# A change to a kernel

A Trainium2 kernel in raw Bass. Each change is traced through the code before it is run; then its result is given, and at the end why.

## The inputs

From the reference program:

~~~python
kernel_name = 'mk_decoder_preln_d1_seqx_r8_8abb14'
~~~

The reference program's inputs, by name, type and shape:

~~~text
x: float32 [64, 64, 128]
ctx_1024: float32 [64, 64, 128]
L0_attn_Wq: float32 [128, 128]
L0_attn_Wk: float32 [128, 32]
L0_attn_Wv: float32 [128, 32]
L0_attn_Wo: float32 [128, 128]
L0_xattn_Wq: float32 [16, 128, 64]
L0_xattn_Wk: float32 [16, 128, 64]
L0_xattn_Wv: float32 [16, 128, 64]
L0_xattn_Wo: float32 [1024, 128]
L0_ffn_Wg: float32 [128, 8]
L0_ffn_bg: float32 [8]
L0_ffn_W1: float32 [8, 128, 512]
L0_ffn_b1: float32 [8, 512]
L0_ffn_W2: float32 [8, 512, 128]
L0_ffn_b2: float32 [8, 128]
~~~

## The kernel

This version passes the check below. Parts that the changes do not touch are left out, as marked.

~~~python
import concourse.bass as bass
from concourse import mybir
from contextlib import ExitStack
FP32 = mybir.dt.float32
FP32R = mybir.dt.float32r
BF16 = mybir.dt.bfloat16
ALU = mybir.AluOpType
ACT = mybir.ActivationFunctionType
AX = mybir.AxisListType
P = 128
BATCH, SEQ, D = 64, 64, 128
STEP = 4
TOK = STEP * SEQ
TPS = TOK // P
STEPS = BATCH // STEP
TILES = BATCH * SEQ // P
EPS = 1e-5
X_PARTS = [0, 1, 2, 3]
H2, HD2 = 16, 64
HALF = H2 // 2
VW = HD2 + 1
H1, G1, HD1 = 16, 4, 8
HG = H1 // G1
MAX_ROW, ALIBI_ROW = 96, 100
E, HID = 8, 512
CH = HID // P
TOPK = 2
ROWS = 2 * P
REGION = BATCH * SEQ + ROWS
RUNS = (TOPK * BATCH * SEQ + E * (ROWS - 1)) // ROWS
FULL = BATCH * SEQ // ROWS
META = D
WIDTH = D + 2
def live(i, n):
    return not isinstance(i, int) or 0 <= i < n
def wait(eng, sem, value):
    if not isinstance(value, int) or value > 0:
        eng.wait_ge(sem, value)
def cap(count, n):
    return min(count, n) if isinstance(count, int) else count
def pipeline(eng, first, last, body, ahead=2, behind=2, steps=STEPS, unroll=2):
    lo = -(-behind // unroll) * unroll
    hi = (steps - ahead) // unroll * unroll
    for s in range(first, lo):
        body(s, s % unroll)
    with eng.Fori(lo // unroll, hi // unroll) as turn:
        for n in range(unroll):
            body(unroll * turn + n, n)
    for s in range(hi, last):
        body(s, s % unroll)
# ... lines 51 to 65 left out
        self.rows = f32r("ca_rows", 2, HALF * SEQ)
# ... lines 67 to 77 left out
def self_attention(nc, x_sb, x_dram, x_loaded, later, w, sem, sb, pb):
    f32 = lambda name, *shape: sb(name, [P, *shape], FP32)
    f32r = lambda name, *shape: sb(name, [P, *shape], FP32R)
    wq_raw, wk_raw = f32("sa_wq_raw", HG * P), f32("sa_wk_raw", G1 * P)
    wq_hi, wq_lo = f32r("sa_wq_hi", HG, P), f32r("sa_wq_lo", HG, P)
    wk_hi, wk_lo = f32r("sa_wk_hi", G1, P), f32r("sa_wk_lo", G1, P)
    wv, wo = f32("sa_wv", P), f32("sa_wo", P)
    ident, ones_gd = later.ident, f32("sa_ones", 2, 32)
    q_rows, k_rows = f32("sa_q_rows", STEP * HG * SEQ), f32("sa_k_rows", STEP * G1 * SEQ)
    half, eps = f32("sa_half", TPS), f32("sa_eps", TPS)
    zeros = f32("sa_zeros", STEP * HG * SEQ)
# ... lines 89 to 92 left out
    q_st = f32r("sa_q_st", 2, STEP, HG, SEQ)
    k_st = f32r("sa_k_st", 2, STEP, G1, SEQ)
    v_bd = f32("sa_v_bd", 2, STEP, 96)
    z = f32("sa_z", 2, 2, P)
# ... lines 97 to 102 left out
    ps_pv = [pb("ps_pv0"), pb("ps_pv1")]
    s_wload = sem("sa_weights_loaded")
    s_prep = sem("sa_weights_split")
    s_zero = sem("sa_zeroed")
    s_stats, s_aggr = sem("sa_stats_done"), sem("sa_mean_var_done")
    s_vare, s_rstd, s_xn = sem("sa_var_eps_done"), sem("sa_rstd_done"), sem("sa_xn_done")
    s_T, s_V, s_proj = sem("sa_transposed"), sem("sa_v_product"), sem("sa_qk_product")
    s_xTf, s_xThi, s_xTlo = sem("sa_xT_copied"), sem("sa_xT_hi_done"), sem("sa_xT_lo_done")
# ... lines 111 to 116 left out
    s_out = [sem("sa_att_out_even"), sem("sa_att_out_odd")]
    moved = lambda s, par: 8 * (s - par) + 16
    by_batch, by_head = [], []
    for n in ("even", "odd"):
        scratch = nc.dram_tensor(f"sa_scratch_{n}", (HG, 32, STEP, SEQ), FP32).ap()
# ... lines 122 to 128 left out
    s_aprod, s_ascaled, s_asplit = sem("ca_a_product"), sem("ca_a_scaled"), sem("ca_a_split")
    s_split = sem("sa_qk_weights_split")
    s_qk, s_rest = sem("sa_qk_weights_loaded"), sem("sa_constant_rows")
    LOADS, LATER = 7, 17
    with nc.Block() as block:
        @block.sync
        def _(sp):
            for dst, src in ((wq_raw[:, :], w["sa_wq"]), (wk_raw[:, :], w["sa_wk"])):
                sp.dma_start(dst, src).then_inc(s_qk, 16)
            for dst, src in ((ident[:, :], w["ident"]), (z[:, :, :, :], w["sa_z"]),
                             (q_rows[MAX_ROW:P, :], w["sa_q_rows"][MAX_ROW:P, :]),
                             (k_rows[MAX_ROW:P, :], w["sa_k_rows"][MAX_ROW:P, :]), (wv[:, :], w["sa_wv"]),
                             (ones_gd[:, :, :], w["sa_ones"]), (wo[:, :], w["sa_wo"])):
                sp.dma_start(dst, src).then_inc(s_wload, 16)
            rest = slice(TPS * X_PARTS[-1], TILES)
            sp.dma_start(x_sb[:, rest, :], x_dram[:, rest, :]).then_inc(x_loaded[-1], 16)
            for dst, src in ((wqT[:, :, :], w["ca_wqT"]), (wkT[:, :, :], w["ca_wkT"]), (wv_raw[:, :], w["ca_wv"]),
                             (later.mask[:, :], w["ca_mask"]), (later.own[0:8, :, :], w["ca_own"]),
                             (pick_raw[:, :], w["ca_pick"]),
                             (later.wo[:, :, :], w["ca_wo"]), (later.wg[:, :], w["ff_wg"]),
                             (later.bg[:, :, :], w["ff_bg"]), (later.index[:, :], w["ff_index"]),
                             (later.dest[:, :, :], w["ff_dest"]), (later.starts[:, :], w["ff_starts"]),
                             (tri_raw[:, :], w["ff_tri"]), (later.thresholds[:, :, :], w["ff_thresholds"]),
                             (later.upto[:, :, :], w["ff_upto"]), (later.run_no[:, :], w["ff_run_no"]),
                             (later.pad[:, :, :], w["ff_pad"])):
                sp.dma_start(dst, src).then_inc(s_later, 16)
            def body(s, par):
                if live(s - 1, STEPS):
                    wait(sp, s_att, s)
                    for b in range(STEP):
                        sp.dma_start(by_batch[1 - par][:, :, b, :], att[32 * b:32 * b + 32, 1 - par, :, :])\
                          .then_inc(s_out[1 - par], 16)
                    wait(sp, s_out[1 - par], STEP * moved(s - 1, 1 - par))
                    sp.dma_start(attT[:, 1 - par, :], by_head[1 - par]).then_inc(s_move[1 - par], 16)
            pipeline(sp, 1, STEPS + 1, body)
        @block.gpsimd
        def _(pool):
            nc.gpsimd.memset(half[:, :], -0.5).then_inc(s_zero, 1)
            nc.gpsimd.memset(v_bd[:, :, :, :], 0.0).then_inc(s_zero, 1)
            nc.gpsimd.memset(eps[:, :], EPS).then_inc(s_zero, 1)
            nc.gpsimd.memset(zeros[:, :], 0.0).then_inc(s_zero, 1)
            pool.wait_ge(s_zero, 4)
            pool.wait_ge(s_wload, 16 * LOADS)
            for st, rows in ((q_st, q_rows), (k_st, k_rows)):
                nc.gpsimd.tensor_tensor(st[MAX_ROW:P, 1, :, :, :].rearrange("p b h q -> p (b h q)"), rows[MAX_ROW:P, :],
                                        zeros[MAX_ROW:P, :], ALU.add).then_inc(s_rest, 1)
            pool.wait_ge(s_rest, 2)
            def body(s, par):
                if live(s + 2, STEPS):
                    wait(pool, s_aggr, s + 3)
                    wait(pool, s_rstd, s + 2)
                    wait(pool, s_reset, s - 1)
                    nc.gpsimd.tensor_tensor(var_eps[:, :], mean_var[:, par, :, 1], eps[:, :], ALU.add).then_inc(s_vare, 1)
                    pool.wait_ge(s_vare, s + 3)
                    nc.gpsimd.tensor_tensor(rstd[:, par, :], var_eps[:, :], half[:, :], ALU.pow).then_inc(s_rstd, 1)
                if live(s - 1, STEPS) and live(s + 1, STEPS):
                    wait(pool, s_ST, STEP * s)
                    if live(s + 2, STEPS):
                        wait(pool, s_rstd, s + 3)
                    wait(pool, s_reset, s - 1)
                    nothing = zeros[MAX_ROW:ALIBI_ROW, :]
                    nc.gpsimd.tensor_tensor(q_st[MAX_ROW:ALIBI_ROW, 1 - par, :, :, :].rearrange("p b h q -> p (b h q)"),
                                            nothing, nothing, ALU.add).then_inc(s_reset, 1)
            pipeline(pool, -2, STEPS, body)
            pool.wait_ge(s_reset, STEPS - 2)
            nc.gpsimd.memset(later.v_bd[:, :, :, :, :, :], 0.0).then_inc(s_cleared, 1)
            nc.gpsimd.memset(later.rows[0:64, :, :].bitcast(FP32), 0.0).then_inc(s_cleared, 1)
            pool.wait_ge(s_cleared, 2)
            for b in range(2):
                nc.gpsimd.memset(later.v_bd[64 * b:64 * b + 64, :, :, :, b, HD2:VW], 1.0).then_inc(s_cleared, 1)
        @block.scalar
        def _(act):
            act.wait_ge(s_wload, 16 * LOADS)
            for st, rows in ((q_st, q_rows), (k_st, k_rows)):
                nc.scalar.copy(st[MAX_ROW:P, 0, :, :, :].rearrange("p b h q -> p (b h q)"),
                               rows[MAX_ROW:P, :]).then_inc(s_prep, 1)
            def high_part(s, par, b):
                wait(act, s_proj, STEP * (s + 1) + b + 1)
                if b == 0:
                    wait(act, s_ST, STEP * s)
                st = (q_st, k_st)[b // 2]
                dst = st[0:96, 1 - par, :, 2 * (b % 2):2 * (b % 2) + 2, :].rearrange("p b h q -> p h b q")
                nc.scalar.copy(dst, ps_proj[b % 2][0:96, :].rearrange("p (h b q) -> p h b q", h=2, b=STEP))\
                  .then_inc(s_hi, 1)
            def slot(s, par, b):
                n = STEP * s + b
                if live(n - 2, BATCH):
                    wait(act, s_ST, n - 1)
                    nc.scalar.activation(probs[:, b % 2, :, :].rearrange("p g n -> p (g n)"), ps_st[:, :],
                                         ACT.Exp).then_inc(s_exp, 1)
                if live(n - 1, BATCH):
                    buf = par if b else 1 - par
                    wait(act, s_Z, n)
                    nc.scalar.copy(q_st[MAX_ROW:P, buf, (b - 1) % STEP, :, :].rearrange("p h q -> p (h q)"),
                                   ps_z[MAX_ROW:P, 0:256]).then_inc(s_rows, 1)
                if live(s + 1, STEPS):
                    for unit in ((), (0, 1), (2,), (3,))[b]:
                        high_part(s, par, unit)
                if b == 1 and live(s + 1, STEPS):
                    wait(act, s_V, s + 2)
                    if isinstance(s, int) and s == -1:
                        act.wait_ge(s_zero, 4)
                    for g2 in range(2):
                        src = ps_t[64 * g2:64 * g2 + 64, :].rearrange("p (b r) -> p b r", b=STEP)[:, :, 0:32]
                        src = src.rearrange("p b (g c) -> p b g c", g=2)[:, :, :, HD1 * g2:HD1 * g2 + HD1]
                        dst = v_bd[64 * g2:64 * g2 + 64, 1 - par, :, :].rearrange("p b (g c) -> p b g c", g=2)
                        nc.scalar.copy(dst[:, :, :, HD1 * g2:HD1 * g2 + HD1], src).then_inc(s_vbd, 1)
                if b == 2 and live(s + 2, STEPS):
                    wait(act, s_T, s + 3)
                    nc.scalar.copy(xT[:, par, :], ps_t[:, 0:TOK]).then_inc(s_xTf, 1)
                    nc.scalar.copy(xT_hi[:, par, :], ps_t[:, 0:TOK]).then_inc(s_xThi, 1)
            def body(s, par):
                for b in range(STEP):
                    slot(s, par, b)
            pipeline(act, -2, STEPS + 1, body)
            act.wait_ge(s_later, 16 * LATER)
            nc.scalar.copy(later.wv_hi[:, :], wv_raw[:, :]).then_inc(s_conv, 1)
            for c in range(4):
                act.wait_ge(s_aprod, c + 1)
                wait(act, s_asplit, 2 * c)
                nc.scalar.mul(a_raw[:, :], ps_proj[c % 2][:, :], HD2 ** -0.5).then_inc(s_ascaled, 1)
            for dst, src in ((later.pick, pick_raw), (later.tri, tri_raw)):
                nc.scalar.copy(dst[:, :], src[:, :]).then_inc(s_conv, 1)
            for buf in range(2):
                nc.scalar.copy(later.rows[64:P, buf, :], later.mask[64:P, :]).then_inc(s_conv, 1)
        @block.vector
        def _(dve):
            dve.wait_ge(s_qk, 32)
            flat = lambda t: t[:, :, :].rearrange("p a n -> p (a n)")
            for n, (raw, hi, lo, scale) in enumerate(((wq_raw, wq_hi, wq_lo, HD1 ** -0.5), (wk_raw, wk_hi, wk_lo, 1.0))):
                nc.vector.tensor_scalar(raw[:, :], raw[:, :], scale, None, ALU.mult).then_inc(s_split, 1)
                dve.wait_ge(s_split, 3 * n + 1)
                nc.vector.tensor_copy(flat(hi), raw[:, :]).then_inc(s_split, 1)
                dve.wait_ge(s_split, 3 * n + 2)
                nc.vector.tensor_tensor(flat(lo), raw[:, :], flat(hi).bitcast(FP32), ALU.subtract).then_inc(s_split, 1)
            dve.wait_ge(s_wload, 16 * LOADS)
            def fold_weights():
                dve.wait_ge(s_conv, 1)
                dve.wait_ge(s_later, 16 * LATER)
                nc.vector.tensor_tensor(later.wv_lo[:, :], wv_raw[:, :], later.wv_hi[:, :].bitcast(FP32), ALU.subtract)
                nc.vector.memset(later.ones[:, :], 1.0)
                nc.vector.tensor_copy(later.filled[:, 0, :], later.starts[:, :])
                for c in range(4):
                    dve.wait_ge(s_ascaled, c + 1)
                    heads = lambda t: t[:, :, :].rearrange("p (a b) n -> p a b n", b=2)[:, 4 * (c // 2):4 * (c // 2) + 4, c % 2, :]
                    full = a_raw[:, :].rearrange("p (a n) -> p a n", a=4)
                    nc.vector.tensor_copy(heads(later.a_hi), full).then_inc(s_asplit, 1)
                    dve.wait_ge(s_asplit, 2 * c + 1)
                    nc.vector.tensor_tensor(heads(later.a_lo), full, heads(later.a_hi).bitcast(FP32), ALU.subtract)\
                        .then_inc(s_asplit, 1)
            def slot(s, par, b):
                n = STEP * s + b
                if b == 1 and live(s + 2, STEPS):
                    dve.wait_ge(s_stats, s + 3)
                def low_part(b):
                    st, rows, j = (q_st, k_st)[b // 2], (64, 32)[b // 2], b % 2
                    wait(dve, s_hi, STEP * (s + 1) + b + 1)
                    dst = st[rows:rows + 32, 1 - par, :, 2 * j:2 * j + 2, :].rearrange("p b h q -> p h b q")
                    nc.vector.tensor_tensor(dst, ps_proj[j][rows:rows + 32, :].rearrange("p (h b q) -> p h b q", h=2, b=STEP),
                                            dst.bitcast(FP32), ALU.subtract).then_inc(s_lo, 1)
                def maxima():
                    if live(n, BATCH):
                        wait(dve, s_S, n + 1)
                        nc.vector.tensor_reduce(z[:, b % 2, :, MAX_ROW:MAX_ROW + G1],
                                                ps_s[:, :].rearrange("p (a g k) -> p a g k", a=2, g=G1),
                                                axis=AX.X, op=ALU.max, negate=True).then_inc(s_max, 1)
                maxima()
                if b == 1 and live(s + 1, STEPS):
                    low_part(0)
                if b == 1 and live(s + 2, STEPS):
                    for t in range(TPS):
                        ins = nc.vector.bn_aggr(mean_var[:, par, t, :], stats[:, par, t, :])
                    ins.then_inc(s_aggr, 1)
                if b == 0 and live(s + 2, STEPS):
                    if isinstance(s, int) and s + 2 in X_PARTS:
                        dve.wait_ge(x_loaded[X_PARTS.index(s + 2)], 16)
                    for t in range(TPS):
                        ins = nc.vector.bn_stats(stats[:, par, t, :], x_sb[:, bass.ds(TPS * (s + 2) + t, 1), :].rearrange("p a n -> p (a n)"))
                    ins.then_inc(s_stats, 1)
                if b == 0 and live(s - 3, STEPS):
                    wait(dve, s_Wo, s - 2)
                    rows = x_sb[:, bass.ds(TPS * (s - 3), TPS), :]
                    nc.vector.tensor_tensor(rows, ps_t[:, 0:TOK].rearrange("p (t n) -> p t n", t=TPS), rows, ALU.add)\
                      .then_inc(s_res, 1)
                if b == 2 and live(s + 2, STEPS):
                    wait(dve, s_rstd, s + 3)
                    for t in range(TPS):
                        ins = nc.vector.tensor_scalar(xn[:, par, t, :], x_sb[:, bass.ds(TPS * (s + 2) + t, 1), :].rearrange("p a n -> p (a n)"),
                                                      mean_var[:, par, t, 0:1], rstd[:, par, t:t + 1],
                                                      ALU.subtract, ALU.mult)
                    ins.then_inc(s_xn, 1)
                if b == 3 and live(s + 2, STEPS):
                    wait(dve, s_xThi, s + 3)
                    wait(dve, s_xTf, s + 3)
                    nc.vector.tensor_tensor(xT_lo[:, par, :], xT[:, par, :], xT_hi[:, par, :].bitcast(FP32),
                                            ALU.subtract).then_inc(s_xTlo, 1)
                if b and live(s + 1, STEPS):
                    low_part(b)
                if b in (1, 2) and live(s - 1, STEPS):
                    wait(dve, s_PV, STEP * s)
                    cols = slice(P * (b - 1), P * b)
                    nc.vector.reciprocal(recip[:, cols], ps_pv[1 - par][:, 256:512][:, cols]).then_inc(s_rec, 1)
                if b == 2 and live(s - 1, STEPS):
                    wait(dve, s_rec, 2 * s)
                    nc.vector.tensor_tensor(att[:, 1 - par, :, :].rearrange("p h q -> p (h q)"), ps_pv[1 - par][:, 0:256],
                                            recip[:, :], ALU.mult).then_inc(s_att, 1)
            def body(s, par):
                for b in range(STEP):
                    slot(s, par, b)
                if isinstance(s, int) and s == STEPS + 1:
                    fold_weights()
            pipeline(dve, -2, STEPS + 3, body, 2, 4)
        @block.tensor
        def _(pe):
            pe.wait_ge(s_wload, 16 * LOADS)
            pe.wait_ge(s_split, 6)
            def fold_weights():
                pe.wait_ge(s_later, 16 * LATER)
                pe.wait_ge(s_lo, STEP * STEPS)
                for c in range(4):
                    wait(pe, s_ascaled, c - 1)
                    for j in range(4):
                        pair, r = 4 * (c // 2) + j, slice(64 * (c % 2), 64 * (c % 2) + 64)
                        ins = nc.tensor.matmul(ps_proj[c % 2][:, j * P:(j + 1) * P], wqT[r, pair, :], wkT[r, pair, :],
                                               start=True, stop=True)
                    ins.then_inc(s_aprod, 1)
            def slot(s, par, b):
                if isinstance(s, int) and s == 0 and b == 0:
                    pe.wait_ge(s_prep, 2)
                    pe.wait_ge(s_rest, 2)
                n = STEP * s + b
                prev = par if b else 1 - par
                if live(n - 1, BATCH):
                    wait(pe, s_max, n)
                    for a in range(2):
                        ins = nc.tensor.transpose(ps_z[:, a * P:(a + 1) * P], z[:, (b - 1) % 2, a, :], ident[:, :])
                    ins.then_inc(s_Z, 1)
                if live(n, BATCH):
                    wait(pe, s_lo, STEP * (s + 1))
                    wait(pe, s_reset, s - 1)
                    for a in range(2):
                        ins = nc.tensor.matmul(ps_s[:, a * 256:(a + 1) * 256],
                                               q_st[:, par, b, 2 * a:2 * a + 2, :].rearrange("p h q -> p (h q)"),
                                               k_st[:, par, b, :, :].rearrange("p g k -> p (g k)"), start=True, stop=True)
                    ins.then_inc(s_S, 1)
                if live(s + 1, STEPS):
                    wait(pe, s_xTlo, s + 2)
                    wait(pe, s_lo, n + STEP - 1)
                    hi, lo = ((wq_hi, wq_lo), (wk_hi, wk_lo))[b // 2]
                    for j in range(2):
                        h = 2 * (b % 2) + j
                        out = ps_proj[b % 2][:, j * TOK:(j + 1) * TOK]
                        nc.tensor.matmul(out, hi[:, h, :], xT_hi[:, 1 - par, :], start=True, stop=False)
                        nc.tensor.matmul(out, lo[:, h, :], xT_hi[:, 1 - par, :], start=False, stop=False)
                        ins = nc.tensor.matmul(out, hi[:, h, :], xT_lo[:, 1 - par, :], start=False, stop=True)
                    ins.then_inc(s_proj, 1)
                if live(n - 2, BATCH):
                    m, owner = (b - 2) % STEP, par if b >= 2 else 1 - par
                    wait(pe, s_exp, n - 1)
                    if b == 2:
                        wait(pe, s_att, s - 1)
                    rows = slice(32 * m, 32 * m + 32)
                    for out, weights in ((0, v_bd[:, owner, m, :]), (256, ones_gd[:, :, :].rearrange("p g c -> p (g c)"))):
                        for gp in range(2):
                            ins = nc.tensor.matmul(ps_pv[owner][rows, out:out + 256], weights[:, 32 * gp:32 * gp + 32],
                                                   probs[:, m % 2, gp, :], start=(gp == 0), stop=(gp == 1),
                                                   tile_position=(0, 32 * m), skip_group_check=True)
# ... lines 396 to 420 left out
                if live(n - 1, BATCH):
                    wait(pe, s_rows, n)
                    wait(pe, s_exp, n - 1)
                    for gp in range(2):
                        ins = nc.tensor.matmul(ps_st[:, gp * 256:(gp + 1) * 256],
                                               k_st[:, prev, (b - 1) % STEP, 2 * gp:2 * gp + 2, :].rearrange("p g k -> p (g k)"),
                                               q_st[:, prev, (b - 1) % STEP, :, :].rearrange("p h q -> p (h q)"),
                                               start=True, stop=True)
                    ins.then_inc(s_ST, 1)
            def body(s, par):
                for b in range(STEP):
                    slot(s, par, b)
                if isinstance(s, int) and s == STEPS:
                    fold_weights()
            pipeline(pe, -2, STEPS + 2, body, 2, 4)
def cross_attention_and_routing(nc, x_sb, rows_dram, later, w1, w2, b1, b2, w, sem, sb, pb):
# ... lines 437 to 440 left out
    v_bd, rows = later.v_bd, later.rows
    keys = f32("keys", 2, TOK)
    ctx_hi, ctx_lo = f32r("ctx_hi", 2, TOK), f32r("ctx_lo", 2, TOK)
    half, eps, zeros = f32("half", TPS), f32("eps", TPS), f32("zeros", TOK)
# ... lines 445 to 449 left out
    raw = f32("raw", 2, HALF * SEQ)
# ... lines 451 to 463 left out
    def write_padding(eng, experts, s_done):
        block_of = lambda first: rows_dram[bass.ds(first, ROWS), :].rearrange("(h p) n -> p h n", p=P)
        eng.wait_ge(s_ends, 1)
        for e in experts:
            end = eng.value_load(ends[0:1, e:e + 1], min_val=0, max_val=E * REGION) if e < E else E * REGION
            eng.dma_start(block_of(end), later.pad[:, :, :]).then_inc(s_done, 16)
        eng.wait_ge(s_done, 16 * len(experts))
# ... lines 471 to 481 left out
    total, both, den = rf("total", TPS), rf("both", TPS), rf("den", TPS)
# ... lines 483 to 489 left out
    S = {n: sem("ca_" + n) for n in names}
# ... lines 491 to 493 left out
    R = {n: sem("ro_" + n) for n in names}
# ... lines 495 to 498 left out
    with nc.Block() as block:
        @block.sync
        def _(sp):
            def body(s, par):
                if live(s + 2, STEPS):
                    wait(sp, S["scores"], 4 * (s + 1))
                    sp.dma_start(keys[:, par, :], w["ctxT"][:, bass.ds(TOK * (s + 2), TOK)]).then_inc(s_keys[par], 16)
                if isinstance(s, int) and s == 0:
                    for dst, src in ((w1[:, :, :], w["ff_w1"]), (w2[:, :, :], w["ff_w2"]), (b1[:, :, :], w["ff_b1"]),
                                     (b2[:, :, :], w["ff_b2"])):
                        sp.dma_start(dst, src).then_inc(R["w_loaded"], 16)
            pipeline(sp, -2, STEPS, body, 3, 2)
            sp.wait_ge(R["w_loaded"], 64)
            write_padding(sp, range(0, 5), s_padded[0])
        @block.gpsimd
        def _(pool):
            nc.gpsimd.memset(half[:, :], -0.5).then_inc(S["zeroed"], 1)
            nc.gpsimd.memset(eps[:, :], EPS).then_inc(S["zeroed"], 1)
            nc.gpsimd.memset(zeros[:, :], 0.0).then_inc(S["zeroed"], 1)
            pool.wait_ge(S["zeroed"], 3)
            def body(s, par):
                if live(s - 3, STEPS):
                    for part in ("xn_copied", "dest", "gates", "places"):
                        wait(pool, R[part], s - 2)
                    wait(pool, R["rows_whole"], s - 3)
                    nc.gpsimd.tensor_tensor(nothing[:, :], half[:, :], half[:, :], ALU.add).then_inc(R["rows_whole"], 1)
                    for t in range(TPS):
                        for k in range(TOPK):
                            at = bass.IndirectOffsetOnAxis(ap=place_u[:, 1 - par, t, k:k + 1], axis=0)
                            nc.gpsimd.indirect_dma_start(rows_dram, at, out_rows[:, 1 - par, t, k, :], None)\
                              .then_inc(s_sent[1 - par], 16)
                if live(s + 3, STEPS):
                    wait(pool, S["mean_var"], s + 4)
                    wait(pool, S["ctx_lo"], s + 2)
                    nc.gpsimd.tensor_tensor(var_eps[:, :], mean_var[:, 1 - par, :, 1], eps[:, :], ALU.add)\
                      .then_inc(S["var_eps"], 1)
                    pool.wait_ge(S["var_eps"], s + 4)
                    nc.gpsimd.tensor_tensor(rstd[:, 1 - par, :], var_eps[:, :], half[:, :], ALU.pow).then_inc(S["rstd"], 1)
                if live(s - 1, STEPS):
                    wait(pool, R["mean_var"], s)
                    nc.gpsimd.tensor_tensor(r_var_eps[:, :], r_mean_var[:, :, 1], eps[:, :], ALU.add)\
                      .then_inc(R["var_eps"], 1)
                    pool.wait_ge(R["var_eps"], s)
                    nc.gpsimd.tensor_tensor(r_rstd[:, :], r_var_eps[:, :], half[:, :], ALU.pow).then_inc(R["rstd"], 1)
                if live(s + 2, STEPS):
                    wait(pool, S["rstd"], cap(s + 4, STEPS))
                    wait(pool, S["ctx_lo"], s + 2)
                    wait(pool, S["fill"], 12 * (s + 1))
                    wait(pool, s_keys[par], 8 * (s + 2 - par) + 16)
                    src = keys[:, par, :]
                    nc.gpsimd.tensor_tensor(ctx_hi[:, par, :], src, zeros[:, :], ALU.add).then_inc(S["ctx_hi"], 1)
                    pool.wait_ge(S["ctx_hi"], s + 3)
                    nc.gpsimd.tensor_tensor(ctx_lo[:, par, :], src, ctx_hi[:, par, :].bitcast(FP32), ALU.subtract)\
                      .then_inc(S["ctx_lo"], 1)
            pipeline(pool, -3, STEPS + 3, body, 3, 4)
            for par in range(2):
                pool.wait_ge(s_sent[par], sent(STEPS - 2 + par, par))
        @block.scalar
        def _(act):
            def slot(s, par, u):
                n = 4 * s + u
                f = n + 4
                if live(n - 1, 4 * STEPS):
                    wait(act, S["shifted"], n)
                    wait(act, S["pv_product"], n - 2)
                    nc.scalar.activation(probs[:, (u - 1) % 2, :, :].rearrange("p h q -> p (h q)"), ps_st[(u - 1) % 2][:, :],
                                         ACT.Exp).then_inc(S["exp"], 1)
                if live(s + 1, STEPS):
                    wait(act, S["fill"], 3 * f + 1)
                    nc.scalar.copy(t_all[:, 1 - par, 4 * u:4 * u + 2, :].rearrange("p h n -> p (h n)"), ps_p[u % 2][:, :])\
                      .then_inc(S["filled"], 1)
                if u == 0 and live(s + 2, STEPS):
                    wait(act, S["transposed"], s + 3)
                    nc.scalar.copy(xT_hi[:, par, :], ps_m[:, 0:TOK]).then_inc(S["xT_hi"], 1)
                if u == 0 and live(s - 3, STEPS):
                    wait(act, R["shifted"], s - 2)
                    nc.scalar.activation(expd[:, :, :].rearrange("p t e -> p (t e)"),
                                         shifted[:, :, :].rearrange("p t e -> p (t e)"), ACT.Exp).then_inc(R["exp"], 1)
                if u == 2 and live(s - 2, STEPS):
                    wait(act, R["transposed"], s - 1)
                    nc.scalar.copy(r_xT[:, :], ps_m[:, 0:TOK]).then_inc(R["xT_copied"], 1)
                if live(s + 1, STEPS):
                    wait(act, S["fill"], 3 * f + 2)
                    nc.scalar.copy(t_all[:, 1 - par, 4 * u + 2:4 * u + 4, :].rearrange("p h n -> p (h n)"),
                                   ps_p[(u + 1) % 2][:, :]).then_inc(S["filled"], 1)
                if live(s + 1, STEPS):
                    wait(act, S["fill"], 3 * f + 3)
                    for b in range(2):
                        nc.scalar.copy(v_bd[64 * b:64 * b + 64, 1 - par, u // 2, HALF * (u % 2):HALF * (u % 2) + HALF, b, 0:HD2],
                                       ps_p[u % 2][64 * b:64 * b + 64, :].rearrange("p (h d) -> p h d", h=HALF))\
                          .then_inc(S["filled"], 1)
                if u == 2 and live(s - 2, STEPS):
                    if live(s - 4, STEPS):
                        wait(act, s_sent[par], sent(s - 4, par))
                    wait(act, R["xn"], s - 1)
                    nc.scalar.copy(out_rows[:, par, :, :, 0:D], r_xn[:, par, :, :].unsqueeze(2).broadcast_to([P, TPS, TOPK, D]))\
                      .then_inc(R["xn_copied"], 1)
            def body(s, par):
                for u in range(4):
                    slot(s, par, u)
            pipeline(act, -2, STEPS + 3, body, 2, 4)
            write_padding(act, range(5, E + 1), s_padded[1])
        @block.vector
        def _(dve):
            tt = nc.vector.tensor_tensor
            def chain(name, per, r, k, ins):
                ins.then_inc(R[name], 1)
                dve.wait_ge(R[name], per * r + k + 1)
            def slot(s, par, u):
# ... lines 608 to 611 left out
                if live(n, 4 * STEPS):
                    wait(dve, S["scores"], n + 1)
                    tt(raw[:, u % 2, :], ps_st[u % 2][:, :], mask[:, :], ALU.add).then_inc(S["raw_copied"], 1)
                if u == 1 and live(s - 3, STEPS):
                    r = s - 3
# ... lines 617 to 631 left out
                if u == 0 and live(s - 3, STEPS):
# ... lines 633 to 645 left out
                    chain("chosen", 1, r, 0, ins)
                    tt(taken[:, :, :], chosen[:, :, 0, :], chosen[:, :, 1, :], ALU.add).then_inc(R["mask"], 1)
                if u == 1 and live(s - 3, STEPS):
                    r, q = s - 3, 1 - par
# ... lines 650 to 664 left out
                    tt(out_rows[:, q, :, :, META], expd[:, :, 0:TOPK],
                       den[:, :].unsqueeze(2).broadcast_to([P, TPS, TOPK]), ALU.mult).then_inc(R["gates"], 1)
                    nc.vector.tensor_copy(out_rows[:, q, :, :, META + 1], dest[:, bass.ds(TPS * r, TPS), :])\
                      .then_inc(R["dest"], 1)
# ... lines 669 to 708 left out
                if u == 0 and live(s + 2, STEPS):
                    wait(dve, S["xT_hi"], s + 3)
                    nc.vector.tensor_tensor(xT_lo[:, par, :], ps_m[:, 0:TOK], xT_hi[:, par, :].bitcast(FP32),
                                            ALU.subtract).then_inc(S["xT_lo"], 1)
                if u == 2 and live(s + 3, STEPS):
                    for t in range(TPS):
# ... lines 715 to 735 left out
                if tile is not None and live(tile, TILES):
                    wait(dve, S["out_product"], tile + 1)
                    row = tile_of_x(tile)
                    nc.vector.tensor_tensor(row, ps_m[:, 0:P], row, ALU.add).then_inc(S["residual"], 1)
            def body(s, par):
                for u in range(4):
                    slot(s, par, u)
# ... lines 743 to 747 left out
            def step(ins):
                n[0] += 1
                ins.then_inc(s_tabled, 1)
                dve.wait_ge(s_tabled, n[0])
# ... lines 752 to 783 left out
            def v_fill(s, par, u):
                f = 4 * s + u + 4
                wait(pe, S["filled"], 4 * f + 1)
                wait(pe, S["ctx_lo"], s + 2)
                cols, tok = slice(512 * (u % 2), 512 * (u % 2) + 512), slice(P * (u // 2), P * (u // 2) + P)
                out = ps_p[u % 2][:, :]
                nc.tensor.matmul(out, ctx_hi[:, 1 - par, tok], wv_hi[:, cols], start=True, stop=False)
                nc.tensor.matmul(out, ctx_lo[:, 1 - par, tok], wv_hi[:, cols], start=False, stop=False)
                nc.tensor.matmul(out, ctx_hi[:, 1 - par, tok], wv_lo[:, cols], start=False, stop=True).then_inc(S["fill"], 1)
# ... lines 793 to 888 left out
            def body(s, par):
                for u in range(4):
                    slot(s, par, u)
            pipeline(pe, -2, STEPS + 3, body, 2, 4)
def experts(nc, rows_dram, result_dram, later, w1, w2, b1, b2, w, sem, sb, pb):
    f32 = lambda name, *shape: sb("ex_" + name, [P, *shape], FP32)
    f32r = lambda name, *shape: sb("ex_" + name, [P, *shape], FP32R)
    HALVES, SLOTS = ROWS // P, 4
    ident, table, rows = later.ident, later.table, f32("rows", SLOTS, HALVES, WIDTH)
# ... lines 898 to 907 left out
    S = {n: sem("ex_" + n) for n in names}
# ... lines 909 to 912 left out
    AHEAD, BEHIND = 3, 7
    with nc.Block() as block:
        @block.sync
        def _(sp):
            def body(r, slot):
                par = slot % 2
                if live(r + 3, RUNS):
                    q = (slot + 3) % SLOTS
                    first = sp.value_load(table[0:1, 1, bass.ds(r + 3, 1)], min_val=0, max_val=E * REGION)
                    wait(sp, S["meta"], r)
                    sp.dma_start(rows[:, q, :, :], rows_dram[bass.ds(first, ROWS), :].rearrange("(h p) n -> p h n", p=P))\
                      .then_inc(s_rows[q], 16)
            pipeline(sp, -3, RUNS, body, ahead=AHEAD, behind=BEHIND, steps=RUNS, unroll=SLOTS)
        @block.gpsimd
        def _(pool):
            nc.gpsimd.memset(nothing[:, :], 0).then_inc(S["nothing"], 1)
            pool.wait_ge(S["nothing"], 1)
            def body(r, slot):
                par = slot % 2
                if live(r - 1, RUNS):
                    wait(pool, S["meta"], r)
                if live(r - 5, RUNS):
                    wait(pool, s_sent[(slot - 1) % SLOTS], sent(r - 5, (slot - 1) % SLOTS))
                wait(pool, S["dest"], r - 1)
                wait(pool, S["scaled"], HALVES * (r - 1))
                if live(r - 1, RUNS):
                    q = (slot - 1) % SLOTS
                    nc.gpsimd.tensor_tensor(dest[:, q, :], going[:, q, :], nothing[:, :], ALU.add).then_inc(S["dest"], 1)
                else:
                    nc.gpsimd.tensor_tensor(nothing[:, :], nothing[:, :], nothing[:, :], ALU.add).then_inc(S["dest"], 1)
                if live(r - 2, RUNS):
                    q = (slot - 2) % SLOTS
                    for h in range(HALVES):
                        at = bass.IndirectOffsetOnAxis(ap=dest[:, q, h:h + 1], axis=0)
                        nc.gpsimd.indirect_dma_start(result_dram, at, y[:, q, h, :], None,
                                                     bounds_check=TOPK * BATCH * SEQ - 1, oob_is_err=False)\
                          .then_inc(s_sent[q], 16)
            pipeline(pool, 1, RUNS + 2, body, ahead=AHEAD, behind=BEHIND, steps=RUNS, unroll=SLOTS)
        @block.scalar
        def _(act):
            nc.scalar.activation(warm[:, :], ident[:, 0:1], ACT.Gelu_apprx_tanh).then_inc(S["warm"], 1)
            def body(r, slot):
                par = slot % 2
                if live(r + 1, RUNS):
                    wait(act, S["transposed"], r + 2)
                    wait(act, S["hidden"], CH * r)
                    nc.scalar.copy(xT_hi[:, 1 - par, :], ps_t[1 - par][:, 0:ROWS]).then_inc(S["xT_hi"], 1)
                if live(r, RUNS):
                    for c in range(CH):
                        wait(act, S["hidden"], CH * r + c + 1)
                        wait(act, S["out"], r - 1)
                        if c == 0:
                            wait(act, S["b1_copied"], r + 1)
                        nc.scalar.activation(hT[:, par, c, :], ps_h[c][:, 0:ROWS], ACT.Gelu_apprx_tanh,
                                             bias=b1_now[:, par, c:c + 1]).then_inc(S["gelu"], 1)
                if live(r - 2, RUNS):
                    q = (slot - 2) % SLOTS
                    wait(act, S["summed"], r - 1)
                    if live(r - 6, RUNS):
                        wait(act, s_sent[q], sent(r - 6, q))
                    for h in range(HALVES):
                        nc.scalar.activation(y[:, q, h, :], summed[:, par, h, :], ACT.Copy, scale=gate[:, q, h:h + 1])\
                          .then_inc(S["scaled"], 1)
            pipeline(act, -1, RUNS + 2, body, ahead=AHEAD, behind=BEHIND, steps=RUNS, unroll=SLOTS)
        @block.vector
        def _(dve):
            tt = nc.vector.tensor_tensor
            def body(r, slot):
                par = slot % 2
                if live(r - 2, RUNS):
                    last = dve.value_load(table[0:1, 0, bass.ds(r - 2, 1)], min_val=0, max_val=E - 1)
                    wait(dve, S["out"], r - 1)
                    wait(dve, S["scaled"], HALVES * (r - 3))
                    tt(summed[:, par, :, :], ps_o[par][:, 0:ROWS].rearrange("p (h n) -> p h n", h=HALVES),
                       b2[:, bass.ds(last, 1), :].broadcast_to([P, HALVES, P]), ALU.add).then_inc(S["summed"], 1)
                if live(r + 1, RUNS):
                    q = (slot + 1) % SLOTS
                    wait(dve, s_rows[q], loaded(r + 1, q))
                    wait(dve, S["transposed"], r + 2)
                    wait(dve, S["scaled"], HALVES * (r - 2))
                    wait(dve, S["dest"], r - 2)
                    nc.vector.tensor_copy(gate[:, q, :], rows[:, q, :, META])
                    nc.vector.tensor_copy(going[:, q, :], rows[:, q, :, META + 1]).then_inc(S["meta"], 1)
                    e = dve.value_load(table[0:1, 0, bass.ds(r + 1, 1)], min_val=0, max_val=E - 1)
                    wait(dve, S["hidden"], CH * r)
                    w1_e = w1[:, bass.ds(e, 1), :].rearrange("p a n -> p (a n)")
                    nc.vector.tensor_copy(w1_now[:, 1 - par, 0:HID], w1_e).then_inc(S["w1_hi"], 1)
                    wait(dve, S["gelu"], CH * r)
                    nc.vector.tensor_copy(b1_now[:, 1 - par, :], b1[:, bass.ds(e, 1), :].rearrange("p a n -> p (a n)"))\
                      .then_inc(S["b1_copied"], 1)
                    dve.wait_ge(S["w1_hi"], r + 2)
                    tt(w1_now[:, 1 - par, HID:2 * HID], w1_e, w1_now[:, 1 - par, 0:HID].bitcast(FP32), ALU.subtract)\
                        .then_inc(S["w1_split"], 1)
                    wait(dve, S["xT_hi"], r + 2)
                    tt(xT_lo[:, 1 - par, :], ps_t[1 - par][:, 0:ROWS], xT_hi[:, 1 - par, :].bitcast(FP32), ALU.subtract)\
                        .then_inc(S["xT_lo"], 1)
                if live(r + 1, RUNS):
                    wait(dve, S["out"], r - 2)
                    nc.vector.tensor_copy(w2_now[:, q, :, :].rearrange("p c n -> p (c n)"),
                                          w2[:, bass.ds(e, 1), :].rearrange("p a n -> p (a n)")).then_inc(S["w2_copied"], 1)
            pipeline(dve, -1, RUNS + 2, body, ahead=AHEAD, behind=BEHIND, steps=RUNS, unroll=SLOTS)
        @block.tensor
        def _(pe):
            def body(r, slot):
                par = slot % 2
                if live(r + 1, RUNS):
                    q = (slot + 1) % SLOTS
                    wait(pe, s_rows[q], loaded(r + 1, q))
                    wait(pe, S["xT_lo"], r)
                    for h in range(HALVES):
                        ins = nc.tensor.transpose(ps_t[1 - par][:, h * P:(h + 1) * P], rows[:, q, h, 0:D], ident[:, :])
                    ins.then_inc(S["transposed"], 1)
                if live(r, RUNS):
                    wait(pe, S["w1_split"], r + 1)
                    wait(pe, S["xT_lo"], r + 1)
                    for c in range(CH):
                        wait(pe, S["gelu"], CH * (r - 1) + c + 1)
                        hi, lo = (w1_now[:, par, part * HID + c * P:part * HID + (c + 1) * P] for part in range(2))
                        for left, right in ((hi, xT_hi), (lo, xT_hi), (hi, xT_lo)):
                            ins = nc.tensor.matmul(ps_h[c][:, 0:ROWS], left, right[:, par, :],
                                                   start=left is hi and right is xT_hi, stop=right is xT_lo)
                        ins.then_inc(S["hidden"], 1)
                if live(r - 1, RUNS):
                    q = 1 - par
                    wait(pe, S["w2_copied"], r)
                    wait(pe, S["summed"], r - 2)
                    for h in range(HALVES):
                        for c in range(CH):
                            wait(pe, S["gelu"], CH * (r - 1) + c + 1)
                            ins = nc.tensor.matmul(ps_o[q][:, h * P:(h + 1) * P], hT[:, q, c, h * P:(h + 1) * P],
                                                   w2_now[:, (slot - 1) % SLOTS, c, :], start=(c == 0), stop=(c == CH - 1))
                    ins.then_inc(S["out"], 1)
            pipeline(pe, -1, RUNS + 1, body, ahead=AHEAD, behind=BEHIND, steps=RUNS, unroll=SLOTS)
def combine(nc, x_sb, result_dram, out_dram, sem, sb):
    PARTS = 8
    TPP = TILES // PARTS
    both = sb("co_both", [P, TILES, TOPK, D], FP32)
# ... lines 1050 to 1054 left out
        def _(sp):
            for n in range(PARTS):
                tiles = slice(TPP * n, TPP * (n + 1))
                sp.dma_start(both[:, tiles, :, :].rearrange("p t k n -> p t (k n)"), result[:, tiles, :]).then_inc(s_both[n], 16)
        @block.vector
        def _(dve):
            for n in range(PARTS):
                tiles = slice(TPP * n, TPP * (n + 1))
                dve.wait_ge(s_both[n], 16)
                for k, s_done in enumerate((s_first, s_added)):
                    if k:
                        dve.wait_ge(s_first, n + 1)
                    nc.vector.tensor_tensor(x_sb[:, tiles, :], x_sb[:, tiles, :], both[:, tiles, k, :], ALU.add)\
                      .then_inc(s_done, 1)
        @block.scalar
        def _(act):
            for n in range(PARTS):
                tiles = slice(TPP * n, TPP * (n + 1))
                act.wait_ge(s_added, n + 1)
                act.dma_start(out_dram[:, tiles, :], x_sb[:, tiles, :]).then_inc(s_stored, 16)
            act.wait_ge(s_stored, 16 * PARTS)
def decoder(nc, x, w, out, phases=3):
    with ExitStack() as ctx:
        x_sb = ctx.enter_context(nc.sbuf_tensor("x_sb", [P, TILES, D], FP32))
        x_loaded = [ctx.enter_context(nc.semaphore(f"x_loaded_{s}")) for s in X_PARTS]
# ... lines 1080 to 1083 left out
            def _(act):
                for s, end, loaded in zip(X_PARTS, X_PARTS[1:], x_loaded):
                    act.dma_start(x_sb[:, TPS * s:TPS * end, :], x_dram[:, TPS * s:TPS * end, :]).then_inc(loaded, 16)
        rows_dram = nc.dram_tensor("rows_by_expert", (E * REGION + ROWS, WIDTH), FP32).ap()
        result_dram = nc.dram_tensor("results_by_token", (TOPK * BATCH * SEQ, D), FP32).ap()
        def stage(part, prefix, *operands):
            with ExitStack() as inner:
                sem = lambda name: inner.enter_context(nc.semaphore(name))
                sb = lambda name, shape, dt: inner.enter_context(nc.sbuf_tensor(name, shape, dt))
                pb = lambda name: inner.enter_context(nc.psum_tensor(prefix + name, [P, 512], FP32))
                part(nc, *operands, w, sem, sb, pb)
        with ExitStack() as weights:
            keep = lambda name, shape, dt: weights.enter_context(nc.sbuf_tensor(name, shape, dt))
# ... lines 1097 to 1102 left out
        with ExitStack() as inner:
            sem = lambda name: inner.enter_context(nc.semaphore(name))
            sb = lambda name, shape, dt: inner.enter_context(nc.sbuf_tensor(name, shape, dt))
            combine(nc, x_sb, result_dram, out_dram, sem, sb)
def laid_out(inputs):
# ... lines 1108 to 1128 left out
    q_rows = np.zeros((P, STEP, HG, SEQ), f)
    q_rows[ALIBI_ROW:ALIBI_ROW + 2 * G1] = parts.reshape(2 * G1, 1, HG, 1)
    k_rows = np.zeros((P, STEP, G1, SEQ), f)
# ... lines 1132 to 1150 left out
    pick[SEQ:P] = np.tile(np.eye(SEQ, dtype=f), 2)
# ... lines 1152 to 1175 left out
def kernel(**inputs):
# ... lines 1177 to 1183 left out
    aps = {n: nc.dram_tensor(n, a.shape, _mybir.dt.from_np(a.dtype), kind="ExternalInput").ap() for n, a in arrays.items()}
    out = nc.dram_tensor("out_x", (BATCH, SEQ, D), FP32, kind="ExternalOutput").ap()
# ... lines 1186 to 1189 left out
~~~

## The check

Each version is built for the chip and then run in the instruction-level simulator with its race detector on. The run must end, and the outputs must be finite and agree with the reference within bounds. A version can fail by a data race, a semaphore race, a deadlock, NaN or inf, wrong values, a read of memory that it has not written, or a refusal by the build. The simulator fills memory that was never written with NaN and refuses most reads of bytes that still belong to an earlier tile.

## Change 1, to the kernel above

~~~diff
--- before.py
+++ after.py
@@ -168,11 +168,12 @@
             nc.gpsimd.memset(eps[:, :], EPS).then_inc(s_zero, 1)
             nc.gpsimd.memset(zeros[:, :], 0.0).then_inc(s_zero, 1)
             pool.wait_ge(s_zero, 4)
-            pool.wait_ge(s_wload, 16 * LOADS)
-            for st, rows in ((q_st, q_rows), (k_st, k_rows)):
-                nc.gpsimd.tensor_tensor(st[MAX_ROW:P, 1, :, :, :].rearrange("p b h q -> p (b h q)"), rows[MAX_ROW:P, :],
-                                        zeros[MAX_ROW:P, :], ALU.add).then_inc(s_rest, 1)
-            pool.wait_ge(s_rest, 2)
+            def constant_rows():
+                pool.wait_ge(s_wload, 16 * LOADS)
+                for st, rows in ((q_st, q_rows), (k_st, k_rows)):
+                    nc.gpsimd.tensor_tensor(st[MAX_ROW:P, 1, :, :, :].rearrange("p b h q -> p (b h q)"), rows[MAX_ROW:P, :],
+                                            zeros[MAX_ROW:P, :], ALU.add).then_inc(s_rest, 1)
+                pool.wait_ge(s_rest, 2)
             def body(s, par):
                 if live(s + 2, STEPS):
                     wait(pool, s_aggr, s + 3)
@@ -181,6 +182,9 @@
                     nc.gpsimd.tensor_tensor(var_eps[:, :], mean_var[:, par, :, 1], eps[:, :], ALU.add).then_inc(s_vare, 1)
                     pool.wait_ge(s_vare, s + 3)
                     nc.gpsimd.tensor_tensor(rstd[:, par, :], var_eps[:, :], half[:, :], ALU.pow).then_inc(s_rstd, 1)
+                if isinstance(s, int) and s == -1:
+                    pool.wait_ge(s_rstd, 2)
+                    constant_rows()
                 if live(s - 1, STEPS) and live(s + 1, STEPS):
                     wait(pool, s_ST, STEP * s)
                     if live(s + 2, STEPS):
@@ -198,10 +202,11 @@
                 nc.gpsimd.memset(later.v_bd[64 * b:64 * b + 64, :, :, :, b, HD2:VW], 1.0).then_inc(s_cleared, 1)
         @block.scalar
         def _(act):
-            act.wait_ge(s_wload, 16 * LOADS)
-            for st, rows in ((q_st, q_rows), (k_st, k_rows)):
-                nc.scalar.copy(st[MAX_ROW:P, 0, :, :, :].rearrange("p b h q -> p (b h q)"),
-                               rows[MAX_ROW:P, :]).then_inc(s_prep, 1)
+            def constant_rows():
+                act.wait_ge(s_wload, 16 * LOADS)
+                for st, rows in ((q_st, q_rows), (k_st, k_rows)):
+                    nc.scalar.copy(st[MAX_ROW:P, 0, :, :, :].rearrange("p b h q -> p (b h q)"),
+                                   rows[MAX_ROW:P, :]).then_inc(s_prep, 1)
             def high_part(s, par, b):
                 wait(act, s_proj, STEP * (s + 1) + b + 1)
                 if b == 0:
@@ -240,6 +245,8 @@
             def body(s, par):
                 for b in range(STEP):
                     slot(s, par, b)
+                if isinstance(s, int) and s == -2:
+                    constant_rows()
             pipeline(act, -2, STEPS + 1, body)
             act.wait_ge(s_later, 16 * LATER)
             nc.scalar.copy(later.wv_hi[:, :], wv_raw[:, :]).then_inc(s_conv, 1)
@@ -253,15 +260,15 @@
                 nc.scalar.copy(later.rows[64:P, buf, :], later.mask[64:P, :]).then_inc(s_conv, 1)
         @block.vector
         def _(dve):
-            dve.wait_ge(s_qk, 32)
-            flat = lambda t: t[:, :, :].rearrange("p a n -> p (a n)")
-            for n, (raw, hi, lo, scale) in enumerate(((wq_raw, wq_hi, wq_lo, HD1 ** -0.5), (wk_raw, wk_hi, wk_lo, 1.0))):
-                nc.vector.tensor_scalar(raw[:, :], raw[:, :], scale, None, ALU.mult).then_inc(s_split, 1)
-                dve.wait_ge(s_split, 3 * n + 1)
-                nc.vector.tensor_copy(flat(hi), raw[:, :]).then_inc(s_split, 1)
-                dve.wait_ge(s_split, 3 * n + 2)
-                nc.vector.tensor_tensor(flat(lo), raw[:, :], flat(hi).bitcast(FP32), ALU.subtract).then_inc(s_split, 1)
-            dve.wait_ge(s_wload, 16 * LOADS)
+            def split_weights():
+                dve.wait_ge(s_qk, 32)
+                flat = lambda t: t[:, :, :].rearrange("p a n -> p (a n)")
+                for n, (raw, hi, lo, scale) in enumerate(((wq_raw, wq_hi, wq_lo, HD1 ** -0.5), (wk_raw, wk_hi, wk_lo, 1.0))):
+                    nc.vector.tensor_scalar(raw[:, :], raw[:, :], scale, None, ALU.mult).then_inc(s_split, 1)
+                    dve.wait_ge(s_split, 3 * n + 1)
+                    nc.vector.tensor_copy(flat(hi), raw[:, :]).then_inc(s_split, 1)
+                    dve.wait_ge(s_split, 3 * n + 2)
+                    nc.vector.tensor_tensor(flat(lo), raw[:, :], flat(hi).bitcast(FP32), ALU.subtract).then_inc(s_split, 1)
             def fold_weights():
                 dve.wait_ge(s_conv, 1)
                 dve.wait_ge(s_later, 16 * LATER)
@@ -335,13 +342,16 @@
             def body(s, par):
                 for b in range(STEP):
                     slot(s, par, b)
+                    if isinstance(s, int) and s == -2 and b == 1:
+                        split_weights()
+                if isinstance(s, int) and s == -1:
+                    dve.wait_ge(s_wload, 16 * LOADS)
                 if isinstance(s, int) and s == STEPS + 1:
                     fold_weights()
             pipeline(dve, -2, STEPS + 3, body, 2, 4)
         @block.tensor
         def _(pe):
             pe.wait_ge(s_wload, 16 * LOADS)
-            pe.wait_ge(s_split, 6)
             def fold_weights():
                 pe.wait_ge(s_later, 16 * LATER)
                 pe.wait_ge(s_lo, STEP * STEPS)
@@ -353,6 +363,8 @@
                                                start=True, stop=True)
                     ins.then_inc(s_aprod, 1)
             def slot(s, par, b):
+                if isinstance(s, int) and s == -1 and b == 0:
+                    pe.wait_ge(s_split, 6)
                 if isinstance(s, int) and s == 0 and b == 0:
                     pe.wait_ge(s_prep, 2)
                     pe.wait_ge(s_rest, 2)
~~~

### Trace

1. The hunks, in the diff's order.
   - Pool: the wait on `s_wload`, the two writes to `q_st`/`k_st` [96:128, buffer 1] and the wait on `s_rest` become `constant_rows()`.
   - Pool `body`: at s = -1, after `rstd`, a wait `s_rstd` >= 2 and then the call.
   - Activation: the `s_wload` wait and the two copies into `q_st`/`k_st` [96:128, buffer 0] (`s_prep`) become a function, called after the four slots of s = -2.
   - Vector: the splits (`wq_raw`, `wk_raw` to hi/lo, `s_qk`, `s_split`) become `split_weights()`, called after slot b = 1 of s = -2. The `s_wload` wait moves to the end of s = -1.
   - Tensor: `s_split` >= 6 moves from the prologue to slot s = -1, b = 0.

2. Do the calls happen exactly once, with integer s? `pipeline(…, ahead=2, behind=2)` gives lo = 2, so s = -2, -1, 0, 1 are plain ints. Vector and tensor use behind = 4, so lo = 4. The Fori trips carry a register expression, which `isinstance(s, int)` excludes, and the tail starts at hi = 14. Each call is met once. Each function is defined before `pipeline` runs. `flat` is now local to `split_weights`; the printed vector block of this phase is complete and uses it nowhere else.

3. Pool, first trips. At s = -2, `s_aggr` >= 1, the `var_eps` add, `s_vare` >= 1, then the pow raises `s_rstd` to 1. At s = -1, `s_aggr` >= 2 and `s_rstd` >= 1, then the pow gives 2. The new wait asks for 2, already issued by pool itself, so it ends. `constant_rows` then needs `s_wload` >= 112 (7 DMAs at 16), and the SP queue issues all seven with no wait. `zeros` was covered by `s_zero` >= 4, still in the prologue, and so were `half` and `eps`.

4. Who first touches buffer 1, partitions 96 to 127? Tensor reads it at s = 1, after the wait `s_rest` >= 2 at s = 0, b = 0. Activation's `s_rows` copy writes `q_st` buffer 1 first at s = 1, b = 1 (buf = par = 1), after `s_Z` >= 5. The fifth `s_Z` comes from a tensor instruction issued behind the `s_rest` wait, so that write is ordered too. Pool's own reset first hits buffer 1 at s = 2 (1 - par = 1), after `s_rest` >= 2 and `s_ST` >= 8. `high_part` writes [0:96] and `low_part` writes [64:96] or [32:64], disjoint from 96. These accesses are ordered.

5. Buffer 0, partitions 96 to 127. Activation's copies follow slot (-2, 3). Tensor reads at s = 0 after `s_prep` >= 2. Activation's own overwrite at s = 0, b = 1 waits `s_Z` >= 1, and tensor issues that transpose after the `s_prep` wait, so both constant copies have completed. Pool's first reset of buffer 0 is at s = 1, after `s_ST` >= 4, which is later still.

6. Did activation lose a guard by starting without `s_wload`? At s = -2 only b = 2 acts: `s_T` >= 1, then copies from `ps_t` to `xT` and `xT_hi`. Neither reads a DMA'd weight. `v_bd` is first written by activation at s = -1, b = 1, behind `s_zero` >= 4. `ps_z` and the exponentials begin at s = 0 or later.

7. Vector before its `s_wload` wait. At (-2, 0), `x_loaded[0]` >= 16 then `bn_stats` (`s_stats` = 1). At (-2, 1), `s_stats` >= 1 then `bn_aggr` (`s_aggr` = 1). Then the split: `s_qk` >= 32 covers both raw loads, which only the two DMAs on `s_qk` feed. For n = 0 the waits are 1 and 2; the third increment makes 3. For n = 1 the waits are 4 and 5; the last increment makes 6. The 4 includes the first `lo`, issued earlier on the same engine, and only vector increments it, so 4 cannot be met while the fourth is unfinished. (-2, 2) reads `mean_var` behind `s_rstd` >= 1, which pool raises only after `s_aggr`. (-2, 3) needs `s_xThi` and `s_xTf` >= 1.

8. Which `s_wload` bytes does vector touch? `z`: `maxima` writes columns 96 to 99 of it, on top of the DMA of `w["sa_z"]`. The first is n = 0 at s = 0, b = 0. The wait sits at the end of s = -1, ahead of it. `low_part` at s = -1 touches only `q_st`/`k_st` rows below 96 and `ps_proj`. `bn_*`, `xn` and `xT_lo` use no loaded constant beyond `x_sb`. The write to `z` is therefore still ordered after the DMA.

9. Tensor and the split weights. At s = -2, `live(s + 1)` is false, so the projections do not run; the transposes of `xn` need `ident`, covered by the prologue's `s_wload` wait. The first read of `wq_hi` is (-1, 0), with the new wait at the very top of that slot. `wk_hi` is read from b = 2, after. Six is the final count, so all four hi/lo tensors are complete. Lines 396 to 420 are left out; they hold the transpose and V/Wo products. Activation's `s_V` >= s + 2 starts at s = -1, which suggests none of that reads split weights at s = -2, though those lines cannot be quoted.

10. Is there a cycle? Vector (-2, 3) waits for activation's (-2, 2), which waits for `s_T` = 1 from tensor, which waits for `s_xn` = 1 from vector (-2, 2), which waits for `s_rstd` = 1 from pool s = -2. Pool's `constant_rows` comes after its s = -1 pow, so vector's `s_rstd` >= 2 is fed before pool stops on the loads. Activation stops only on DMAs after (-2, 3). Tensor at (-1, 0) stops on a split that vector issues before (-2, 2), hence before `s_xn` = 1. Tensor at s = 0 needs `s_rest` 2 and `s_prep` 2, and neither producer waits for tensor's s = 0: pool reaches its call after `s_aggr` >= 2, from vector (-1, 1). That slot runs `low_part(0)` before `bn_aggr`, so it needs `s_hi` = 1, that is activation (-1, 1), which needs `s_proj` = 1 from tensor (-1, 0). That chain leads back only to `xT_lo` and the split. No cycle.

11. Later trips. Pool s = 0 and beyond, the middle Fori trips and the tail use unchanged waits and totals: `s_rest` ends at 2, `s_prep` at 2, `s_split` at 6, and `s_rstd` gains no increment. No tensor is added, and the operands and engines of every moved instruction are the same.

12. The riskiest new access is vector's `maxima` write to the DMA-loaded `z`; `dve.wait_ge(s_wload, 16 * LOADS)` at the end of s = -1 closes it. Next is the read of `wq_hi` at (-1, 0), closed by the moved `s_split` >= 6. No fault was found in the printed lines, so the forecast is a pass, with the hidden tensor lines as the remaining doubt.

Verdict before the run: it passes the check (chance of passing: 93 in 100).

### Result

The version passed the check.

## Why change 1 passed

A near version failed with a data race:

~~~text
RaceCondition: Serialization hazard (Pool instruction with Q7 core 6 reading SBUF partitions 96-111 then Pool instruction with Q7 core 0 reading SBUF partitions 96-111): the earlier instruction is Pool instruction #13 and engine Pool is only synchronized with Pool instructions through #12 when the current instruction issues; two Q7 cores both reading, or both writing, the same 16 SBUF partitions at the same time can corrupt data and hang the Pool engine (seen on trn2 hardware). Make the Pool engine wait for the earlier instruction's completion before it issues the current one.
Earlier instruction:
[cut]
~~~

From that version to this one:

~~~diff
--- before.py
+++ after.py
@@ -184,4 +184,5 @@
                     nc.gpsimd.tensor_tensor(rstd[:, par, :], var_eps[:, :], half[:, :], ALU.pow).then_inc(s_rstd, 1)
                 if isinstance(s, int) and s == -1:
+                    pool.wait_ge(s_rstd, 2)
                     constant_rows()
                 if live(s - 1, STEPS) and live(s + 1, STEPS):
~~~

The change moves Pool's two constant-row writes from the prologue to a place directly behind `rstd`'s `ALU.pow` at s = -1. That pow covers all partitions from 0, so Q7 core 6 reads 96-111. The moved `tensor_tensor` has operands `rows[MAX_ROW:P, :]` and `zeros[MAX_ROW:P, :]`, which start at 96; counted from there, core 0 reads 96-111. The message states the rule: two cores reading, or both writing, the same 16 partitions need a Pool wait for the earlier instruction.

`pool.wait_ge(s_rstd, 2)` supplies it. Each pow adds 1, so 2 means that the pow of s = -1 is complete. `s_vare` >= 2 orders only the add before that pow. The near version differs by this line alone, and its message matches: core 6, then core 0, with the earlier instruction unsynchronized. Its numbered instruction is likely the pow, since the named text is cut.

Before the change the writes followed `pool.wait_ge(s_zero, 4)`, which completed the four memsets. On the far side, `pool.wait_ge(s_rest, 2)` moved along inside `constant_rows()` and still separates them from the full-partition work of s = 0. The Trainium skill says that consecutive Pool instructions are not a barrier between the cores. The two moved instructions share the start 96, so the same core serves the same partitions in both.

On a chip. No chip run of this version is shown, and a pass in the simulator leaves that open.

The trace in hindsight. The forecast was right. Steps 3 to 5 and 10 close ordering and deadlock, but the deciding Pool hazard was never examined. Step 3 says only that the wait "asks for 2, already issued by pool itself, so it ends", which is true yet misses what it protects. Step 12 is false in "The riskiest new access is vector's `maxima` write": the near version broke at Pool's start-96 read behind the start-0 pow, closed by `s_rstd` >= 2. The recounted semaphore values stand. Step 9 rested on left-out tensor lines; the pass settles, for the simulator, the doubt that they read split weights too early.

To carry over. When a Pool instruction with a non-zero start partition is moved behind one starting at 0, map Q7 cores from each operand's start and check for a completion wait on the immediate predecessor, and another before the next start-0 instruction.
